# A change to a kernel

A Trainium2 kernel in Tile for eight cores. Each change is traced through the code before it is run; then its result is given, and at the end why.

## The reference

~~~python
import numpy as np
import jax
import jax.numpy as jnp
def _softmax(x, axis=-1):
    return jax.nn.softmax(x, axis=axis)
def _gelu(x):
    return jax.nn.gelu(x, approximate=True)
def _silu(x):
    return jax.nn.silu(x)
def _sigmoid(x):
    return jax.nn.sigmoid(x)
def _layernorm(x, axis=-1, eps=1e-05):
    m = jnp.mean(x, axis=axis, keepdims=True)
    v = jnp.var(x, axis=axis, keepdims=True)
    return (x - m) / jnp.sqrt(v + eps)
def _scatter_add(tgt, idx, src, axis=0):
    return tgt.at[idx].add(src)
def _segment_sum(src, seg, n):
    return jax.ops.segment_sum(src, seg, n)
kernel_name = 'mk_rec_standalone_d1_rec_r8_b4fa67'
def setup_float32(seed: int=0):
    np.random.seed(seed)
    _w = jnp.asarray
    def _rec_inputs():
        import jax
        import jax.numpy as jnp
        _rk = jax.random.key(0)
        r_x = -9.29491e-05 + 1.00016 * jax.random.normal(jax.random.fold_in(_rk, 1), (2048, 39, 64), jnp.float32)
        return r_x
    r_x = _rec_inputs()
    def _L0_rec_setup():
        import jax, jax.numpy as jnp
        import numpy as np
        key = jax.random.key(0)
        ks = jax.random.split(key, 4)
        B, F, D, A = (256, 39, 64, 64)
        x = jax.random.normal(ks[0], (B, F, D), dtype=jnp.float32)
        W_w = jax.random.normal(ks[1], (D, A), dtype=jnp.float32) * (1.0 / np.sqrt(D))
        b_w = jnp.zeros((A,), dtype=jnp.float32)
        W_h = jax.random.normal(ks[2], (A,), dtype=jnp.float32) * (1.0 / np.sqrt(A))
        b_h = jnp.zeros((1,), dtype=jnp.float32)
        W_p = jax.random.normal(ks[3], (D, 1), dtype=jnp.float32) * (1.0 / np.sqrt(D))
        b_p = jnp.zeros((1,), dtype=jnp.float32)
        return {'x': x, 'W_w': W_w, 'b_w': b_w, 'W_h': W_h, 'b_h': b_h, 'W_p': W_p, 'b_p': b_p}
    _L0_rec_all = _L0_rec_setup()
    _L0_rec_in = {k: v for k, v in _L0_rec_all.items() if k in ('W_w', 'b_w', 'W_h', 'b_h', 'W_p', 'b_p')}
    del _L0_rec_all
    return {'r_x': r_x, 'L0_rec_W_w': _L0_rec_in['W_w'], 'L0_rec_b_w': _L0_rec_in['b_w'], 'L0_rec_W_h': _L0_rec_in['W_h'], 'L0_rec_b_h': _L0_rec_in['b_h'], 'L0_rec_W_p': _L0_rec_in['W_p'], 'L0_rec_b_p': _L0_rec_in['b_p']}
def reference_float32(r_x, L0_rec_W_w, L0_rec_b_w, L0_rec_W_h, L0_rec_b_h, L0_rec_W_p, L0_rec_b_p):
    import jax
    import jax.numpy as jnp
    def _L0_rec_ref(x, W_w, b_w, W_h, b_h, W_p, b_p):
        import jax, jax.numpy as jnp
        import numpy as np
        B, F, D = x.shape
        row, col = np.triu_indices(F, k=1)
        ip = x[:, row, :] * x[:, col, :]
        hidden = jax.nn.relu(jnp.einsum('bpd,da->bpa', ip, W_w) + b_w)
        logits = jnp.einsum('bpa,a->bp', hidden, W_h) + b_h[0]
        a = jax.nn.softmax(logits, axis=1)[:, :, None]
        pooled = jnp.sum(a * ip, axis=1)
        return pooled @ W_p + b_p
    y = _L0_rec_ref(r_x, L0_rec_W_w, L0_rec_b_w, L0_rec_W_h, L0_rec_b_h, L0_rec_W_p, L0_rec_b_p)
    return y
_drawn_inputs = setup_float32
def setup_float32(seed=0):
    import zlib
    import numpy as np
    out = dict(_drawn_inputs(seed))
    spreads = {'L0_rec_b_w': (0.0, 0.1)}
    factors = {}
    for name, (base, spread) in spreads.items():
        noise = np.random.default_rng([zlib.crc32(name.encode()), seed]).standard_normal(out[name].shape)
        drawn = base * np.exp(spread * noise) if base else spread * noise
        out[name] = jnp.asarray(drawn.astype(out[name].dtype))
    for name, factor in factors.items():
        out[name] = (out[name] * factor).astype(out[name].dtype)
    return out
def setup_inputs():
    return {k: jnp.asarray(v).astype(jnp.bfloat16) for k, v in setup_float32(0).items()}
def reference(**inputs):
    out = reference_float32(**{k: v.astype(jnp.float32) for k, v in inputs.items()})
    return jax.tree.map(lambda v: v.astype(jnp.bfloat16), out)
~~~

## The kernel

This version passes the check below.

~~~python
import numpy as np
import concourse.bass as bass
from concourse import mybir
from concourse.masks import make_identity
BF = mybir.dt.bfloat16
F32 = mybir.dt.float32
AF = mybir.ActivationFunctionType
ALU = mybir.AluOpType
AX = mybir.AxisListType
F = 39
D = 64
S = 128
ROW = F
NP = 741
UP = 8
NU = (NP + UP - 1) // UP
TU = 3
TP = UP * TU
NT = (NP + TP - 1) // TP
NB = 10
NH = 8
SEGU = 32
FX = 58
def input_shard_spec():
    return {"r_x": (("core_a", "core_b", "hbm"), None, None)}
def unit_pairs(u):
    return u * UP, min(NP, u * UP + UP)
def tile_pieces(t):
    a, b = t * TP, min(NP, t * TP + TP)
    out = []
    while a < b:
        e = min(b, (a // ROW + 1) * ROW)
        out.append((a, e))
        a = e
    return out
def plan():
    ops = []
    LAT = 260
    seg_of = lambda u: u // SEGU
    nseg = (NU + SEGU - 1) // SEGU
    free = dict(PE=3000, ACT=3000, DVE=3000, POOL=3000)
    tile_eng = {}
    piece_done = {}
    ip_ready = [None] * NU
    dve_q, pool_q = [], []
    next_dve, pool_cur = 0, None
    main_next = 0
    bufs = dict(A0=0, A1=0, D=0)
    relu_q = dict(ACT=[], DVE=[])
    relu_done = {}
    g_todo, lg_todo = [], []
    g_done_t, lg_done_t = [None] * NU, [None] * NU
    seg_cnt = [0] * nseg
    seg_need = [2 * len([u for u in range(NU) if seg_of(u) == s]) for s in range(nseg)]
    seg_open_t = [0] + [None] * (nseg - 1)
    seg_pe_done = [None] * nseg
    evac = {}
    misc = dict(ACT=[], DVE=[])
    tile_units = lambda t: [u for u in range(t * TU, min(NU, t * TU + TU))]
    def tile_free(t):
        if t < NB:
            return True
        return all(g_done_t[u] is not None for u in tile_units(t - NB))
    def ip_cost(eng, n):
        return (66 + 64 * n) / 0.96 if eng == "DVE" else 128 * n * 1.96 + 90
    def finish_tile_piece(t, a, e, when):
        for p in range(a, e):
            piece_done[p] = when + LAT
        for u in tile_units(t):
            if ip_ready[u] is None:
                x, y = unit_pairs(u)
                if all(p in piece_done for p in range(x, y)):
                    ip_ready[u] = max(piece_done[p] for p in range(x, y))
    state = dict(dve_pieces=[], pool_pieces=[], assigned=0)
    assigned = set()
    def lookahead(t):
        n = 0
        u = main_next
        while u < NU and ip_ready[u] is not None and ip_ready[u] <= t + 300:
            n += 1
            u += 1
        return n
    def maybe_seg_done(s, when):
        if seg_cnt[s] == seg_need[s]:
            seg_pe_done[s] = when + LAT
            if s < nseg - 1:
                def mk(bank):
                    def cb(w):
                        evac[(s, bank)] = w
                        if (s, 0) in evac and (s, 1) in evac:
                            r = max(evac[(s, 0)], evac[(s, 1)]) + LAT
                            seg_open_t[s + 1] = r
                            def after_max(w2):
                                def after_exp(w3, h):
                                    misc["DVE"].append((w3 + LAT, ("ttr", s, h), 420, None, 5))
                                for h in (0, 1):
                                    misc["ACT"].append((w2 + LAT, ("exp", s, h), 420, (lambda h: (lambda w3: after_exp(w3, h)))(h), 5))
                            misc["DVE"].append((r, ("max", s), 850, after_max, 5))
                    return cb
                misc["ACT"].append((seg_pe_done[s], ("evac", s, 0), 500, mk(0), 0))
                misc["DVE"].append((seg_pe_done[s], ("evac", s, 1), 620, mk(1), 0))
    t = 3000
    while True:
        done = main_next == NU and not g_todo and not lg_todo and all(x is not None for x in lg_done_t) and not misc["ACT"] and not misc["DVE"]
        if done:
            break
        assert t < 400000, "planner stuck"
        if free["POOL"] <= t:
            if not state["pool_pieces"]:
                base = max(next_dve, main_next // TU)
                cand = None
                for k in range(max(base + 2, 2), min(NT, base + 8)):
                    if k not in assigned and tile_free(k):
                        cand = k
                        break
                if cand is not None and cand < NT - 2:
                    assigned.add(cand)
                    tile_eng[cand] = "POOL"
                    state["pool_pieces"] = [(cand, a, e) for a, e in tile_pieces(cand)]
            if state["pool_pieces"]:
                k, a, e = state["pool_pieces"].pop(0)
                d = ip_cost("POOL", e - a)
                ops.append((t, "POOL", ("ip", k, a, e)))
                free["POOL"] = t + d
                finish_tile_piece(k, a, e, t + d)
        if free["ACT"] <= t:
            pick = None
            for i, m in enumerate(misc["ACT"]):
                if m[0] <= t:
                    pick = i
                    break
            if pick is not None:
                m = misc["ACT"].pop(pick)
                ops.append((t, "ACT", m[1]))
                free["ACT"] = t + m[2]
                if m[3]:
                    m[3](t + m[2])
            elif relu_q["ACT"] and relu_q["ACT"][0][0] <= t:
                r, u, b = relu_q["ACT"].pop(0)
                n = unit_pairs(u)[1] - unit_pairs(u)[0]
                d = (173 + 128 * n) / 1.2
                ops.append((t, "ACT", ("relu", u, b)))
                free["ACT"] = t + d
                bufs[b] = t + d + LAT
                relu_done[u] = t + d + LAT
                lg_todo.append(u)
        if free["DVE"] <= t:
            pick = None
            for i, m in enumerate(misc["DVE"]):
                if m[0] <= t and (m[4] == 0 or lookahead(t) >= 2):
                    pick = i
                    break
            la = lookahead(t)
            can_ip = bool(state["dve_pieces"])
            if not can_ip:
                k = next_dve
                while k in assigned:
                    k += 1
                if k < NT and tile_free(k):
                    can_ip = True
            relu_ok = relu_q["DVE"] and relu_q["DVE"][0][0] <= t
            if pick is not None:
                m = misc["DVE"].pop(pick)
                ops.append((t, "DVE", m[1]))
                free["DVE"] = t + m[2]
                if m[3]:
                    m[3](t + m[2])
            elif relu_ok and (la >= 2 or not can_ip):
                r, u, b = relu_q["DVE"].pop(0)
                n = unit_pairs(u)[1] - unit_pairs(u)[0]
                d = (120 + 128 * n) / 0.96
                ops.append((t, "DVE", ("relu", u, b)))
                free["DVE"] = t + d
                bufs[b] = t + d + LAT
                relu_done[u] = t + d + LAT
                lg_todo.append(u)
            elif can_ip and la < 9:
                if not state["dve_pieces"]:
                    while next_dve in assigned:
                        next_dve += 1
                    assigned.add(next_dve)
                    tile_eng[next_dve] = "DVE"
                    state["dve_pieces"] = [(next_dve, a, e) for a, e in tile_pieces(next_dve)]
                k, a, e = state["dve_pieces"].pop(0)
                d = ip_cost("DVE", e - a)
                ops.append((t, "DVE", ("ip", k, a, e)))
                free["DVE"] = t + d
                finish_tile_piece(k, a, e, t + d)
        if free["PE"] <= t:
            did = False
            u = main_next
            if u < NU and ip_ready[u] is not None and ip_ready[u] <= t:
                b = None
                if bufs["A0"] is not None and bufs["A0"] <= t:
                    b = "A0"
                elif bufs["A1"] is not None and bufs["A1"] <= t:
                    b = "A1"
                elif bufs["D"] is not None and bufs["D"] <= t and u < NU - 2:
                    b = "D"
                if b is not None:
                    ops.append((t, "PE", ("main", u, b)))
                    free["PE"] = t + 290
                    bufs[b] = None
                    relu_q["DVE" if b == "D" else "ACT"].append((t + 290 + LAT, u, b))
                    main_next += 1
                    g_todo.append(u)
                    did = True
            if not did:
                for q, kind, dn in ((lg_todo, "lg", lg_done_t), (g_todo, "g", g_done_t)):
                    for u in q:
                        s = seg_of(u)
                        if seg_open_t[s] is None or seg_open_t[s] > t:
                            continue
                        if kind == "lg" and relu_done[u] > t:
                            continue
                        n = unit_pairs(u)[1] - unit_pairs(u)[0]
                        d = n * 27
                        ops.append((t, "PE", (kind, u)))
                        free["PE"] = t + d
                        dn[u] = t + d
                        q.remove(u)
                        seg_cnt[s] += 1
                        maybe_seg_done(s, t + d)
                        did = True
                        break
                    if did:
                        break
        t += 20
    return ops, t
def kernel(tc, ins, outs):
    nc = tc.nc
    x, Ww, bw = ins["r_x"], ins["L0_rec_W_w"], ins["L0_rec_b_w"]
    Wh, Wp, bp = ins["L0_rec_W_h"], ins["L0_rec_W_p"], ins["L0_rec_b_p"]
    nseg = (NU + SEGU - 1) // SEGU
    ops, _ = plan()
    with tc.sbuf_pool(name="sb", bufs=1) as sb, tc.psum_pool(name="ps", bufs=1) as ps:
        xs = sb.tile([S, 2, F, D], BF, name="xs")
        xT = sb.tile([128, FX, S], BF, name="xT")
        ident = sb.tile([128, 128], BF, name="ident")
        identf = sb.tile([128, 128], F32, name="identf")
        ww = sb.tile([128, D], BF, name="ww")
        whp = sb.tile([128, 2], BF, name="whp")
        b16 = sb.tile([128, 1], BF, name="b16")
        bias = sb.tile([128, 1], F32, name="bias")
        bp16 = sb.tile([128, 1], BF, name="bp16")
        bpf = sb.tile([128, 1], F32, name="bpf")
        ipt = [sb.tile([128, TP * S], BF, name=f"ip{k}") for k in range(NB)]
        hid = [sb.tile([128, UP * S], BF, name=f"hid{k}") for k in range(NH)]
        SEGP = SEGU * UP
        lg = [sb.tile([128, 2, 2, SEGP], F32, name=f"lg{k}") for k in range(nseg - 1)]
        E = sb.tile([128, 2, SEGP], F32, name="E")
        scr = sb.tile([128, 2, SEGP], F32, name="scr")
        nm = sb.tile([128, nseg, 2], F32, name="nm")
        sm = sb.tile([128, nseg, 2], F32, name="sm")
        num = sb.tile([128, nseg, 2], F32, name="num")
        PB = {k: ps.tile([128, UP * S], F32, name=f"P{k}") for k in ("A0", "A1", "D")}
        R = [ps.tile([128, 512], F32, name=f"R{k}") for k in (0, 1)]
        xv = x[:, :, :].rearrange("(h s) f d -> s h f d", s=S)
        groups = [(0, 13), (13, 26), (26, 39)]
        nc.sync.dma_start(out=xs[:, :, 0:13, :], in_=xv[:, :, 0:13, :])
        nc.scalar.dma_start(out=xs[:, :, 13:26, :], in_=xv[:, :, 13:26, :])
        nc.sync.dma_start(out=xs[:, :, 26:39, :], in_=xv[:, :, 26:39, :])
        for b in (0, 64):
            nc.gpsimd.dma_start(out=ww[b:b + 64, :], in_=Ww[:, :])
            nc.gpsimd.dma_start(out=whp[b:b + 64, 0:1], in_=Wh[:].rearrange("(a o) -> a o", o=1))
            nc.gpsimd.dma_start(out=whp[b:b + 64, 1:2], in_=Wp[:, :])
            nc.gpsimd.dma_start(out=b16[b:b + 64, :], in_=bw[:].rearrange("(a o) -> a o", o=1))
        nc.gpsimd.dma_start(out=bp16[0:2, :], in_=bp[:].rearrange("(a o) -> a o", o=1).to_broadcast([2, 1]))
        make_identity(nc, ident[:])
        make_identity(nc, identf[:])
        nc.vector.tensor_copy(bias[:], b16[:])
        nc.vector.tensor_copy(bpf[0:2, :], bp16[0:2, :])
        slots = [(PB["A0"], 0), (PB["A0"], 8), (PB["A1"], 0), (PB["A1"], 8), (PB["D"], 0)]
        for k, (P, off) in enumerate(slots):
            f0, f1 = 8 * k, min(F, 8 * k + 8)
            pv = P[:].bitcast(BF).rearrange("p (f s) -> p f s", s=S)
            for f in range(f0, f1):
                for h in (0, 1):
                    nc.tensor.transpose(pv[64 * h:64 * h + 64, off + f - f0, :], xs[:, h, f, :], ident[:])
            src = pv[:, off:off + f1 - f0, :]
            (nc.vector.tensor_copy if k % 2 == 0 else nc.scalar.copy)(xT[:, f0:f1, :], src)
        nc.sync.dma_start(out=xT[:, F:FX, :], in_=xT[:, 0:FX - F, :])
        def lgview(base, h, c0, nch):
            raise NotImplementedError
        def emit(eng, op):
            kind = op[0]
            if kind == "ip":
                _, k, a, e = op
                dl = a // ROW + 1
                i0, n = a % ROW, e - a
                o = (a - k * TP) * S
                en = nc.vector if eng == "DVE" else nc.gpsimd
                en.tensor_tensor(
                    ipt[k % NB][:, o:o + n * S],
                    xT[:, i0:i0 + n, :].rearrange("p f s -> p (f s)"),
                    xT[:, i0 + dl:i0 + dl + n, :].rearrange("p f s -> p (f s)"),
                    ALU.mult,
                )
            elif kind == "main":
                _, u, b = op
                a, e = unit_pairs(u)
                src = ipt[(u // TU) % NB]
                for q in range(2):
                    n = min(4, e - a - 4 * q)
                    if n <= 0:
                        continue
                    o = (u % TU) * UP * S + q * 512
                    for half in (0, 1):
                        rt = 64 * half
                        lo = 64 * (half ^ q)
                        for c in (0, 32):
                            nc.tensor.matmul(
                                PB[b][lo + c:lo + c + 32, q * 512:q * 512 + n * S],
                                ww[rt:rt + 64, c:c + 32],
                                src[rt:rt + 64, o:o + n * S],
                                start=True, stop=True,
                            )
            elif kind == "relu":
                _, u, b = op
                n = unit_pairs(u)[1] - unit_pairs(u)[0]
                parts = [(0, n * S, 128)]
                dst, src = hid[u % NH], PB[b]
                if eng == "ACT":
                    nc.scalar.activation(dst[:, 0:n * S], src[:, 0:n * S], AF.Relu, bias=bias[:])
                else:
                    nc.vector.tensor_scalar(dst[:, 0:n * S], src[:, 0:n * S], bias[:], 0.0, ALU.add, ALU.max)
            elif kind in ("lg", "g"):
                _, u = op
                a, e = unit_pairs(u)
                base = a - (u // SEGU) * SEGP
                for p in range(e - a):
                    for rt in (0, 1):
                        for j in range(4):
                            if kind == "lg":
                                w = hid[u % NH][64 * rt:64 * rt + 64, p * S + 32 * j:p * S + 32 * j + 32]
                                col = base + p
                            else:
                                o = (u % TU) * UP * S + p * S + 32 * j
                                w = ipt[(u // TU) % NB][64 * rt:64 * rt + 64, o:o + 32]
                                col = SEGP + base + p
                            nc.tensor.matmul(
                                R[rt][32 * j:32 * j + 32, col:col + 1], w,
                                whp[64 * rt:64 * rt + 64, (0 if kind == "lg" else 1):(1 if kind == "lg" else 2)],
                                start=True, stop=True,
                            )
            elif kind == "evac":
                _, s, bank = op
                en = nc.scalar.copy if eng == "ACT" else nc.vector.tensor_copy
                en(lg[s][:, bank, :, :].rearrange("p k n -> p (k n)"), R[bank][:])
            elif kind == "max":
                _, s = op
                v = lg[s][:, :, 0, :].rearrange("p b (m q k) -> p b m q k", q=2, k=4)
                for h in (0, 1):
                    nc.vector.tensor_tensor(scr[:, h, 0:128].rearrange("p (m k) -> p m k", k=4), v[:, h, :, 0, :], v[:, 1 - h, :, 1, :], ALU.max)
                nc.vector.tensor_reduce(nm[:, s, :], scr[:, :, 0:128], AX.X, ALU.max, negate=True)
            elif kind == "exp":
                _, s, h = op
                src = half_view(lg[s], h)
                nc.scalar.activation(E[:, h, :].rearrange("p (m q k) -> p m q k", q=2, k=4), src, AF.Exp, bias=nm[:, s, h:h + 1], accum_out=sm[:, s, h:h + 1])
            elif kind == "ttr":
                _, s, h = op
                nc.vector.tensor_tensor_reduce(scr[:, h, :], E[:, h, :], lg[s][:, h, 1, :], 1.0, 0.0, ALU.mult, ALU.add, num[:, s, h:h + 1])
            else:
                raise AssertionError(op)
        def half_view(t, h):
            v = t[:, h, 0, :].rearrange("p (m q k) -> p m q k", q=2, k=4)
            o = t[:, 1 - h, 0, :].rearrange("p (m q k) -> p m q k", q=2, k=4)
            ap = [list(z) for z in v.ap]
            bank = o.offset - v.offset
            ap[2][0] = ap[2][0] + bank
            return bass.AP(tensor=v.tensor, offset=v.offset, ap=ap)
        with tc.manual_schedule(engines={mybir.EngineType.PE, mybir.EngineType.Activation, mybir.EngineType.DVE, mybir.EngineType.Pool}):
            for _, eng, op in ops:
                emit(eng, op)
            s = nseg - 1
            n0 = NP - s * SEGP
            ncp = (n0 + 7) // 8 * 8
            ll = sb.tile([128, 2, 2, SEGP], F32, name="ll")
            nc.vector.memset(ll[:, :, 0, n0:ncp], -3.0e38)
            nc.vector.memset(ll[:, :, 1, n0:ncp], 0.0)
            for k in (0, 1):
                en = nc.scalar.copy if k == 0 else nc.vector.tensor_copy
                en(ll[:, k, :, 0:n0], R[k][:].rearrange("p (t n) -> p t n", t=2)[:, :, 0:n0])
            v = ll[:, :, 0, 0:ncp].rearrange("p b (m q k) -> p b m q k", q=2, k=4)
            for h in (0, 1):
                nc.vector.tensor_tensor(scr[:, h, 0:ncp // 2].rearrange("p (m k) -> p m k", k=4), v[:, h, :, 0, :], v[:, 1 - h, :, 1, :], ALU.max)
            nc.vector.tensor_reduce(nm[:, s, :], scr[:, :, 0:ncp // 2], AX.X, ALU.max, negate=True)
            for h in (0, 1):
                hv = half_view(ll, h)[:, 0:ncp // 8, :, :]
                nc.scalar.activation(E[:, h, 0:ncp].rearrange("p (m q k) -> p m q k", q=2, k=4), hv, AF.Exp, bias=nm[:, s, h:h + 1], accum_out=sm[:, s, h:h + 1])
                nc.vector.tensor_tensor_reduce(scr[:, h, 0:ncp], E[:, h, 0:ncp], ll[:, h, 1, 0:ncp], 1.0, 0.0, ALU.mult, ALU.add, num[:, s, h:h + 1])
            nmm = sb.tile([128, 2], F32, name="nmm")
            wgt = sb.tile([128, nseg, 2], F32, name="wgt")
            tot = sb.tile([128, 2, 2], F32, name="tot")
            rec = sb.tile([128, 2], F32, name="rec")
            y = sb.tile([128, 2], F32, name="y")
            nc.vector.tensor_reduce(nmm[:], nm[:].rearrange("p s h -> p h s"), AX.X, ALU.min)
            for h in (0, 1):
                nc.scalar.activation(wgt[:, :, h], nm[:, :, h], AF.Exp, bias=nmm[:, h:h + 1], scale=-1.0)
            for q, src in ((0, sm), (1, num)):
                nc.vector.tensor_mul(src[:], src[:], wgt[:])
                nc.vector.tensor_reduce(tot[:, q, :], src[:].rearrange("p s h -> p h s"), AX.X, ALU.add)
            nc.vector.reciprocal(rec[:], tot[:, 0, :])
            nc.vector.tensor_mul(y[:], tot[:, 1, :], rec[:])
            yT = PB["A0"][0:2, 0:128]
            nc.tensor.transpose(yT, y[:], identf[:])
            mine = sb.tile([2, S], BF, name="mine")
            every = sb.tile([2, 8, S], BF, name="every")
            nc.vector.tensor_scalar(mine[:], yT, bpf[0:2, :], None, ALU.add)
        with tc.collective(replica_groups=[list(range(8))], shared_outs=[every[:]], sems=1) as cc:
            (recv,) = cc.sems
            cc.remote_dma_broadcast_einops(every[:], mine[:], remote_sem=recv, repeat="R p f -> S p R f")
            cc.wait_inc(recv, 16, acquire=[every[:]])
        nc.sync.dma_start(out=outs[0][:, :].rearrange("(r h s) o -> h r (s o)", r=8, h=2), in_=every[:])
~~~

## The check

Each version is built for the chip and then run in the instruction-level simulator with its race detector on. The run must end, and the outputs must be finite and agree with the reference within bounds. A version can fail by a data race, a semaphore race, a deadlock, NaN or inf, wrong values, a read of memory that it has not written, or a refusal by the build. The simulator fills memory that was never written with NaN and refuses most reads of bytes that still belong to an earlier tile. Tile gives a tile its slot at its first write; tiles of one tag take their slots in the order in which the code first writes them, while other ready work may be reordered; a deadlock over slots is found when the kernel is built. The race detector takes semaphore waits and drains, with what follows from them, as order. Queue order serves between TensorE's matmuls and transposes, except in the row-tile case below; on another engine it does not order a compute instruction's write after an earlier compute instruction's read, whatever the distance. It also counts as data races, when nothing orders them, two engines on one PSUM bank and 32-partition quadrant, reads included; two matmuls from different row tiles of one tiling mode into one bank and quadrant; and two Pool instructions in which different Q7 cores both read or both write the same 16 partitions, the cores being counted from each operand's start partition. A wait on an engine's compute instruction covers its earlier compute instructions. Most reads of SBUF or PSUM bytes last written under another tensor's name are refused, padding included.

## Change 1, to the kernel above

~~~diff
--- before.py
+++ after.py
@@ -17,9 +17,10 @@
 TU = 3
 TP = UP * TU
 NT = (NP + TP - 1) // TP
-NB = 10
-NH = 8
+NB = 14
+NH = 18
 SEGU = 32
+NSEG = (NU + SEGU - 1) // SEGU
 FX = 58
 def input_shard_spec():
     return {"r_x": (("core_a", "core_b", "hbm"), None, None)}
@@ -35,195 +36,133 @@
     return out
 def plan():
     ops = []
-    LAT = 260
-    seg_of = lambda u: u // SEGU
-    nseg = (NU + SEGU - 1) // SEGU
-    free = dict(PE=3000, ACT=3000, DVE=3000, POOL=3000)
-    tile_eng = {}
-    piece_done = {}
-    ip_ready = [None] * NU
-    dve_q, pool_q = [], []
-    next_dve, pool_cur = 0, None
-    main_next = 0
+    LAT = 220
+    T0 = 3000
+    free = dict(PE=T0, ACT=T0, DVE=T0, POOL=T0)
+    piece_done, ip_ready = {}, [None] * NU
     bufs = dict(A0=0, A1=0, D=0)
     relu_q = dict(ACT=[], DVE=[])
-    relu_done = {}
-    g_todo, lg_todo = [], []
-    g_done_t, lg_done_t = [None] * NU, [None] * NU
-    seg_cnt = [0] * nseg
-    seg_need = [2 * len([u for u in range(NU) if seg_of(u) == s]) for s in range(nseg)]
-    seg_open_t = [0] + [None] * (nseg - 1)
-    seg_pe_done = [None] * nseg
-    evac = {}
-    misc = dict(ACT=[], DVE=[])
-    tile_units = lambda t: [u for u in range(t * TU, min(NU, t * TU + TU))]
-    def tile_free(t):
-        if t < NB:
-            return True
-        return all(g_done_t[u] is not None for u in tile_units(t - NB))
+    relu_done, lg_todo, lg_done = {}, [], [None] * NU
+    units_of_seg = [[u for u in range(NU) if u // SEGU == s] for s in range(NSEG)]
+    seg_left = [len(z) for z in units_of_seg]
+    seg_open = [0] + [None] * (NSEG - 1)
+    misc = dict(ACT=[], DVE=[], PE=[])
+    pieces = dict(DVE=[], POOL=[])
+    assigned = set()
+    st = dict(main=0, segs=0)
+    tile_units = lambda t: range(t * TU, min(NU, t * TU + TU))
+    def tile_free(k):
+        return k < NB or all(lg_done[u] is not None for u in tile_units(k - NB))
+    def hid_free(u):
+        return u < NH or lg_done[u - NH] is not None
     def ip_cost(eng, n):
         return (66 + 64 * n) / 0.96 if eng == "DVE" else 128 * n * 1.96 + 90
-    def finish_tile_piece(t, a, e, when):
+    def run_piece(eng, t):
+        k, a, e = pieces[eng].pop(0)
+        d = ip_cost(eng, e - a)
+        ops.append((t, eng, ("ip", k, a, e)))
+        free[eng] = t + d
         for p in range(a, e):
-            piece_done[p] = when + LAT
-        for u in tile_units(t):
-            if ip_ready[u] is None:
-                x, y = unit_pairs(u)
-                if all(p in piece_done for p in range(x, y)):
-                    ip_ready[u] = max(piece_done[p] for p in range(x, y))
-    state = dict(dve_pieces=[], pool_pieces=[], assigned=0)
-    assigned = set()
+            piece_done[p] = t + d + LAT
+        for u in tile_units(k):
+            x, y = unit_pairs(u)
+            if ip_ready[u] is None and all(p in piece_done for p in range(x, y)):
+                ip_ready[u] = max(piece_done[p] for p in range(x, y))
     def lookahead(t):
-        n = 0
-        u = main_next
+        u = st["main"]
         while u < NU and ip_ready[u] is not None and ip_ready[u] <= t + 300:
-            n += 1
             u += 1
-        return n
-    def maybe_seg_done(s, when):
-        if seg_cnt[s] == seg_need[s]:
-            seg_pe_done[s] = when + LAT
-            if s < nseg - 1:
-                def mk(bank):
-                    def cb(w):
-                        evac[(s, bank)] = w
-                        if (s, 0) in evac and (s, 1) in evac:
-                            r = max(evac[(s, 0)], evac[(s, 1)]) + LAT
-                            seg_open_t[s + 1] = r
-                            def after_max(w2):
-                                def after_exp(w3, h):
-                                    misc["DVE"].append((w3 + LAT, ("ttr", s, h), 420, None, 5))
-                                for h in (0, 1):
-                                    misc["ACT"].append((w2 + LAT, ("exp", s, h), 420, (lambda h: (lambda w3: after_exp(w3, h)))(h), 5))
-                            misc["DVE"].append((r, ("max", s), 850, after_max, 5))
-                    return cb
-                misc["ACT"].append((seg_pe_done[s], ("evac", s, 0), 500, mk(0), 0))
-                misc["DVE"].append((seg_pe_done[s], ("evac", s, 1), 620, mk(1), 0))
-    t = 3000
-    while True:
-        done = main_next == NU and not g_todo and not lg_todo and all(x is not None for x in lg_done_t) and not misc["ACT"] and not misc["DVE"]
-        if done:
-            break
+        return u - st["main"]
+    def close_segment(s, when):
+        left = dict(ev=2, ttr=2)
+        last = s == NSEG - 1
+        def ev(w):
+            left["ev"] -= 1
+            if left["ev"] == 0:
+                misc["PE"].append((w + LAT, ("tr", s), 1500, tr))
+        def tr(w):
+            for h in (0, 1):
+                misc["DVE"].append((w + LAT, ("max", s, h), 340, (lambda h: lambda w2: misc["ACT"].append((w2 + LAT, ("exp", s, h), 520, ex(h))))(h)))
+        def ex(h):
+            return lambda w3: misc["DVE"].append((w3 + LAT, ("ttr", s, h), 420, tt))
+        def tt(w):
+            left["ttr"] -= 1
+            if left["ttr"] == 0:
+                st["segs"] += 1
+                if not last:
+                    seg_open[s + 1] = w + LAT
+        misc["ACT"].append((when + LAT, ("evac", s, 0), 480, ev))
+        misc["DVE"].append((when + LAT, ("evac", s, 1), 600, ev))
+    def run_misc(eng, t):
+        for i, m in enumerate(misc[eng]):
+            if m[0] <= t:
+                misc[eng].pop(i)
+                ops.append((t, eng, m[1]))
+                free[eng] = t + m[2]
+                m[3](t + m[2])
+                return True
+        return False
+    def run_relu(eng, t):
+        _, u, b = relu_q[eng].pop(0)
+        n = unit_pairs(u)[1] - unit_pairs(u)[0]
+        d = (173 + 128 * n) / 1.2 if eng == "ACT" else (120 + 128 * n) / 0.96
+        ops.append((t, eng, ("relu", u, b)))
+        free[eng] = t + d
+        bufs[b] = t + d + LAT
+        relu_done[u] = t + d + LAT
+        lg_todo.append(u)
+    t = T0
+    while st["segs"] < NSEG:
         assert t < 400000, "planner stuck"
         if free["POOL"] <= t:
-            if not state["pool_pieces"]:
-                base = max(next_dve, main_next // TU)
-                cand = None
-                for k in range(max(base + 2, 2), min(NT, base + 8)):
+            if not pieces["POOL"]:
+                base = max(min(k for k in range(NT + 99) if k not in assigned), st["main"] // TU)
+                for k in range(max(base + 2, 2), min(NT - 1, base + 7)):
                     if k not in assigned and tile_free(k):
-                        cand = k
+                        assigned.add(k)
+                        pieces["POOL"] = [(k, a, e) for a, e in tile_pieces(k)]
                         break
-                if cand is not None and cand < NT - 2:
-                    assigned.add(cand)
-                    tile_eng[cand] = "POOL"
-                    state["pool_pieces"] = [(cand, a, e) for a, e in tile_pieces(cand)]
-            if state["pool_pieces"]:
-                k, a, e = state["pool_pieces"].pop(0)
-                d = ip_cost("POOL", e - a)
-                ops.append((t, "POOL", ("ip", k, a, e)))
-                free["POOL"] = t + d
-                finish_tile_piece(k, a, e, t + d)
-        if free["ACT"] <= t:
-            pick = None
-            for i, m in enumerate(misc["ACT"]):
-                if m[0] <= t:
-                    pick = i
-                    break
-            if pick is not None:
-                m = misc["ACT"].pop(pick)
-                ops.append((t, "ACT", m[1]))
-                free["ACT"] = t + m[2]
-                if m[3]:
-                    m[3](t + m[2])
-            elif relu_q["ACT"] and relu_q["ACT"][0][0] <= t:
-                r, u, b = relu_q["ACT"].pop(0)
-                n = unit_pairs(u)[1] - unit_pairs(u)[0]
-                d = (173 + 128 * n) / 1.2
-                ops.append((t, "ACT", ("relu", u, b)))
-                free["ACT"] = t + d
-                bufs[b] = t + d + LAT
-                relu_done[u] = t + d + LAT
-                lg_todo.append(u)
-        if free["DVE"] <= t:
-            pick = None
-            for i, m in enumerate(misc["DVE"]):
-                if m[0] <= t and (m[4] == 0 or lookahead(t) >= 2):
-                    pick = i
-                    break
+            if pieces["POOL"]:
+                run_piece("POOL", t)
+        if free["ACT"] <= t and not run_misc("ACT", t):
+            if relu_q["ACT"] and relu_q["ACT"][0][0] <= t and hid_free(relu_q["ACT"][0][1]):
+                run_relu("ACT", t)
+        if free["DVE"] <= t and not run_misc("DVE", t):
             la = lookahead(t)
-            can_ip = bool(state["dve_pieces"])
-            if not can_ip:
-                k = next_dve
-                while k in assigned:
-                    k += 1
-                if k < NT and tile_free(k):
-                    can_ip = True
-            relu_ok = relu_q["DVE"] and relu_q["DVE"][0][0] <= t
-            if pick is not None:
-                m = misc["DVE"].pop(pick)
-                ops.append((t, "DVE", m[1]))
-                free["DVE"] = t + m[2]
-                if m[3]:
-                    m[3](t + m[2])
-            elif relu_ok and (la >= 2 or not can_ip):
-                r, u, b = relu_q["DVE"].pop(0)
-                n = unit_pairs(u)[1] - unit_pairs(u)[0]
-                d = (120 + 128 * n) / 0.96
-                ops.append((t, "DVE", ("relu", u, b)))
-                free["DVE"] = t + d
-                bufs[b] = t + d + LAT
-                relu_done[u] = t + d + LAT
-                lg_todo.append(u)
-            elif can_ip and la < 9:
-                if not state["dve_pieces"]:
-                    while next_dve in assigned:
-                        next_dve += 1
-                    assigned.add(next_dve)
-                    tile_eng[next_dve] = "DVE"
-                    state["dve_pieces"] = [(next_dve, a, e) for a, e in tile_pieces(next_dve)]
-                k, a, e = state["dve_pieces"].pop(0)
-                d = ip_cost("DVE", e - a)
-                ops.append((t, "DVE", ("ip", k, a, e)))
-                free["DVE"] = t + d
-                finish_tile_piece(k, a, e, t + d)
+            if not pieces["DVE"]:
+                k = min(k for k in range(NT + 99) if k not in assigned)
+                if k < NT and tile_free(k) and la < 9:
+                    assigned.add(k)
+                    pieces["DVE"] = [(k, a, e) for a, e in tile_pieces(k)]
+            if relu_q["DVE"] and relu_q["DVE"][0][0] <= t and hid_free(relu_q["DVE"][0][1]) and (la >= 2 or not pieces["DVE"]):
+                run_relu("DVE", t)
+            elif pieces["DVE"]:
+                run_piece("DVE", t)
         if free["PE"] <= t:
-            did = False
-            u = main_next
+            u = st["main"]
+            b = None
             if u < NU and ip_ready[u] is not None and ip_ready[u] <= t:
-                b = None
-                if bufs["A0"] is not None and bufs["A0"] <= t:
-                    b = "A0"
-                elif bufs["A1"] is not None and bufs["A1"] <= t:
-                    b = "A1"
-                elif bufs["D"] is not None and bufs["D"] <= t and u < NU - 2:
-                    b = "D"
-                if b is not None:
-                    ops.append((t, "PE", ("main", u, b)))
-                    free["PE"] = t + 290
-                    bufs[b] = None
-                    relu_q["DVE" if b == "D" else "ACT"].append((t + 290 + LAT, u, b))
-                    main_next += 1
-                    g_todo.append(u)
-                    did = True
-            if not did:
-                for q, kind, dn in ((lg_todo, "lg", lg_done_t), (g_todo, "g", g_done_t)):
-                    for u in q:
-                        s = seg_of(u)
-                        if seg_open_t[s] is None or seg_open_t[s] > t:
-                            continue
-                        if kind == "lg" and relu_done[u] > t:
-                            continue
-                        n = unit_pairs(u)[1] - unit_pairs(u)[0]
-                        d = n * 27
-                        ops.append((t, "PE", (kind, u)))
-                        free["PE"] = t + d
-                        dn[u] = t + d
-                        q.remove(u)
-                        seg_cnt[s] += 1
-                        maybe_seg_done(s, t + d)
-                        did = True
+                for c in ("A0", "A1", "D"):
+                    if bufs[c] is not None and bufs[c] <= t and (c != "D" or u < NU - 2):
+                        b = c
                         break
-                    if did:
+            if b is not None:
+                ops.append((t, "PE", ("main", u, b)))
+                free["PE"] = t + 290
+                bufs[b] = None
+                relu_q["DVE" if b == "D" else "ACT"].append((t + 290 + LAT, u, b))
+                st["main"] += 1
+            elif not run_misc("PE", t):
+                for u in lg_todo:
+                    s = u // SEGU
+                    if seg_open[s] is not None and seg_open[s] <= t and relu_done[u] <= t:
+                        ops.append((t, "PE", ("lgg", u)))
+                        free["PE"] = t + 290
+                        lg_done[u] = t + 290
+                        lg_todo.remove(u)
+                        seg_left[s] -= 1
+                        if seg_left[s] == 0:
+                            close_segment(s, t + 290)
                         break
         t += 20
     return ops, t
@@ -231,7 +170,6 @@
     nc = tc.nc
     x, Ww, bw = ins["r_x"], ins["L0_rec_W_w"], ins["L0_rec_b_w"]
     Wh, Wp, bp = ins["L0_rec_W_h"], ins["L0_rec_W_p"], ins["L0_rec_b_p"]
-    nseg = (NU + SEGU - 1) // SEGU
     ops, _ = plan()
     with tc.sbuf_pool(name="sb", bufs=1) as sb, tc.psum_pool(name="ps", bufs=1) as ps:
         xs = sb.tile([S, 2, F, D], BF, name="xs")
@@ -240,36 +178,33 @@
         identf = sb.tile([128, 128], F32, name="identf")
         ww = sb.tile([128, D], BF, name="ww")
         whp = sb.tile([128, 2], BF, name="whp")
+        hot = sb.tile([128, 2, 64], BF, name="hot")
         b16 = sb.tile([128, 1], BF, name="b16")
         bias = sb.tile([128, 1], F32, name="bias")
         bp16 = sb.tile([128, 1], BF, name="bp16")
         bpf = sb.tile([128, 1], F32, name="bpf")
         ipt = [sb.tile([128, TP * S], BF, name=f"ip{k}") for k in range(NB)]
         hid = [sb.tile([128, UP * S], BF, name=f"hid{k}") for k in range(NH)]
-        SEGP = SEGU * UP
-        lg = [sb.tile([128, 2, 2, SEGP], F32, name=f"lg{k}") for k in range(nseg - 1)]
-        E = sb.tile([128, 2, SEGP], F32, name="E")
-        scr = sb.tile([128, 2, SEGP], F32, name="scr")
-        nm = sb.tile([128, nseg, 2], F32, name="nm")
-        sm = sb.tile([128, nseg, 2], F32, name="sm")
-        num = sb.tile([128, nseg, 2], F32, name="num")
+        rs = sb.tile([128, 2, 512], F32, name="rs")
+        E = sb.tile([128, 2, 256], F32, name="E")
+        scr = sb.tile([128, 2, 256], F32, name="scr")
+        nm = sb.tile([128, NSEG, 2], F32, name="nm")
+        sm = sb.tile([128, NSEG, 2], F32, name="sm")
+        num = sb.tile([128, NSEG, 2], F32, name="num")
         PB = {k: ps.tile([128, UP * S], F32, name=f"P{k}") for k in ("A0", "A1", "D")}
-        R = [ps.tile([128, 512], F32, name=f"R{k}") for k in (0, 1)]
+        R = ps.tile([128, 2, 512], F32, name="R")
         xv = x[:, :, :].rearrange("(h s) f d -> s h f d", s=S)
-        groups = [(0, 13), (13, 26), (26, 39)]
-        nc.sync.dma_start(out=xs[:, :, 0:13, :], in_=xv[:, :, 0:13, :])
-        nc.scalar.dma_start(out=xs[:, :, 13:26, :], in_=xv[:, :, 13:26, :])
-        nc.sync.dma_start(out=xs[:, :, 26:39, :], in_=xv[:, :, 26:39, :])
+        make_identity(nc, ident[:])
+        nc.sync.dma_start(out=xs[:, :, 0:8, :], in_=xv[:, :, 0:8, :])
+        nc.scalar.dma_start(out=xs[:, :, 8:24, :], in_=xv[:, :, 8:24, :])
+        nc.sync.dma_start(out=xs[:, :, 24:39, :], in_=xv[:, :, 24:39, :])
         for b in (0, 64):
-            nc.gpsimd.dma_start(out=ww[b:b + 64, :], in_=Ww[:, :])
+            nc.sync.dma_start(out=ww[b:b + 64, :], in_=Ww[:, :])
+            nc.gpsimd.dma_start(out=b16[b:b + 64, :], in_=bw[:].rearrange("(a o) -> a o", o=1))
             nc.gpsimd.dma_start(out=whp[b:b + 64, 0:1], in_=Wh[:].rearrange("(a o) -> a o", o=1))
             nc.gpsimd.dma_start(out=whp[b:b + 64, 1:2], in_=Wp[:, :])
-            nc.gpsimd.dma_start(out=b16[b:b + 64, :], in_=bw[:].rearrange("(a o) -> a o", o=1))
         nc.gpsimd.dma_start(out=bp16[0:2, :], in_=bp[:].rearrange("(a o) -> a o", o=1).to_broadcast([2, 1]))
-        make_identity(nc, ident[:])
-        make_identity(nc, identf[:])
-        nc.vector.tensor_copy(bias[:], b16[:])
-        nc.vector.tensor_copy(bpf[0:2, :], bp16[0:2, :])
+        nc.vector.memset(hot[:], 0.0)
         slots = [(PB["A0"], 0), (PB["A0"], 8), (PB["A1"], 0), (PB["A1"], 8), (PB["D"], 0)]
         for k, (P, off) in enumerate(slots):
             f0, f1 = 8 * k, min(F, 8 * k + 8)
@@ -280,8 +215,21 @@
             src = pv[:, off:off + f1 - f0, :]
             (nc.vector.tensor_copy if k % 2 == 0 else nc.scalar.copy)(xT[:, f0:f1, :], src)
         nc.sync.dma_start(out=xT[:, F:FX, :], in_=xT[:, 0:FX - F, :])
-        def lgview(base, h, c0, nch):
-            raise NotImplementedError
+        nc.vector.tensor_copy(bias[:], b16[:])
+        nc.vector.tensor_copy(hot[:, :, 31], whp[:])
+        nc.vector.tensor_copy(bpf[0:2, :], bp16[0:2, :])
+        make_identity(nc, identf[:])
+        order = [op[1] for _, _, op in ops if op[0] == "lgg"]
+        seg_first = {s: min(i for i, u in enumerate(order) if u // SEGU == s) for s in range(NSEG)}
+        seg_last = {s: max(i for i, u in enumerate(order) if u // SEGU == s) for s in range(NSEG)}
+        pos = {u: i for i, u in enumerate(order)}
+        def half_logits(h, nk):
+            v = R[:, h, :].rearrange("p (k n) -> p k n", n=128)
+            e, o = v[:, :, 0:nk], R[:, 1 - h, :].rearrange("p (k n) -> p k n", n=128)[:, :, 32:32 + nk]
+            ap = [list(z) for z in e.ap]
+            return bass.AP(tensor=e.tensor, offset=e.offset, ap=[ap[0], [o.offset - e.offset, 2]] + ap[1:])
+        def half_g(h):
+            return R[:, h, :].rearrange("p (k n) -> p k n", n=128)[:, :, 64:128]
         def emit(eng, op):
             kind = op[0]
             if kind == "ip":
@@ -302,12 +250,9 @@
                 src = ipt[(u // TU) % NB]
                 for q in range(2):
                     n = min(4, e - a - 4 * q)
-                    if n <= 0:
-                        continue
                     o = (u % TU) * UP * S + q * 512
                     for half in (0, 1):
-                        rt = 64 * half
-                        lo = 64 * (half ^ q)
+                        rt, lo = 64 * half, 64 * (half ^ q)
                         for c in (0, 32):
                             nc.tensor.matmul(
                                 PB[b][lo + c:lo + c + 32, q * 512:q * 512 + n * S],
@@ -317,80 +262,59 @@
                             )
             elif kind == "relu":
                 _, u, b = op
-                n = unit_pairs(u)[1] - unit_pairs(u)[0]
-                parts = [(0, n * S, 128)]
+                n = (unit_pairs(u)[1] - unit_pairs(u)[0]) * S
                 dst, src = hid[u % NH], PB[b]
                 if eng == "ACT":
-                    nc.scalar.activation(dst[:, 0:n * S], src[:, 0:n * S], AF.Relu, bias=bias[:])
+                    nc.scalar.activation(dst[:, 0:n], src[:, 0:n], AF.Relu, bias=bias[:])
                 else:
-                    nc.vector.tensor_scalar(dst[:, 0:n * S], src[:, 0:n * S], bias[:], 0.0, ALU.add, ALU.max)
-            elif kind in ("lg", "g"):
+                    nc.vector.tensor_scalar(dst[:, 0:n], src[:, 0:n], bias[:], 0.0, ALU.add, ALU.max)
+            elif kind == "lgg":
                 _, u = op
                 a, e = unit_pairs(u)
-                base = a - (u // SEGU) * SEGP
-                for p in range(e - a):
-                    for rt in (0, 1):
-                        for j in range(4):
-                            if kind == "lg":
-                                w = hid[u % NH][64 * rt:64 * rt + 64, p * S + 32 * j:p * S + 32 * j + 32]
-                                col = base + p
-                            else:
-                                o = (u % TU) * UP * S + p * S + 32 * j
-                                w = ipt[(u // TU) % NB][64 * rt:64 * rt + 64, o:o + 32]
-                                col = SEGP + base + p
+                s, k = u // SEGU, u % SEGU
+                for q in range(2):
+                    n = min(4, e - a - 4 * q) * S
+                    for w, src, o in ((0, hid[u % NH], q * 512), (1, ipt[(u // TU) % NB], (u % TU) * UP * S + q * 512)):
+                        ct = 64 * w + 32 * q
+                        for rt in (0, 1):
                             nc.tensor.matmul(
-                                R[rt][32 * j:32 * j + 32, col:col + 1], w,
-                                whp[64 * rt:64 * rt + 64, (0 if kind == "lg" else 1):(1 if kind == "lg" else 2)],
-                                start=True, stop=True,
+                                R[ct:ct + 32, rt, 0:n],
+                                hot[64 * rt:64 * rt + 64, w, 31 - k:63 - k],
+                                src[64 * rt:64 * rt + 64, o:o + n],
+                                start=pos[u] == seg_first[s], stop=pos[u] == seg_last[s],
                             )
             elif kind == "evac":
                 _, s, bank = op
-                en = nc.scalar.copy if eng == "ACT" else nc.vector.tensor_copy
-                en(lg[s][:, bank, :, :].rearrange("p k n -> p (k n)"), R[bank][:])
-            elif kind == "max":
-                _, s = op
-                v = lg[s][:, :, 0, :].rearrange("p b (m q k) -> p b m q k", q=2, k=4)
-                for h in (0, 1):
-                    nc.vector.tensor_tensor(scr[:, h, 0:128].rearrange("p (m k) -> p m k", k=4), v[:, h, :, 0, :], v[:, 1 - h, :, 1, :], ALU.max)
-                nc.vector.tensor_reduce(nm[:, s, :], scr[:, :, 0:128], AX.X, ALU.max, negate=True)
-            elif kind == "exp":
+                (nc.scalar.copy if eng == "ACT" else nc.vector.tensor_copy)(rs[:, bank, :], R[:, bank, :])
+            elif kind == "tr":
+                for bank in (0, 1):
+                    for k in range(4):
+                        nc.tensor.transpose(R[:, bank, 128 * k:128 * k + 128], rs[:, bank, 128 * k:128 * k + 128], identf[:])
+            else:
                 _, s, h = op
-                src = half_view(lg[s], h)
-                nc.scalar.activation(E[:, h, :].rearrange("p (m q k) -> p m q k", q=2, k=4), src, AF.Exp, bias=nm[:, s, h:h + 1], accum_out=sm[:, s, h:h + 1])
-            elif kind == "ttr":
-                _, s, h = op
-                nc.vector.tensor_tensor_reduce(scr[:, h, :], E[:, h, :], lg[s][:, h, 1, :], 1.0, 0.0, ALU.mult, ALU.add, num[:, s, h:h + 1])
-            else:
-                raise AssertionError(op)
-        def half_view(t, h):
-            v = t[:, h, 0, :].rearrange("p (m q k) -> p m q k", q=2, k=4)
-            o = t[:, 1 - h, 0, :].rearrange("p (m q k) -> p m q k", q=2, k=4)
-            ap = [list(z) for z in v.ap]
-            bank = o.offset - v.offset
-            ap[2][0] = ap[2][0] + bank
-            return bass.AP(tensor=v.tensor, offset=v.offset, ap=ap)
-        with tc.manual_schedule(engines={mybir.EngineType.PE, mybir.EngineType.Activation, mybir.EngineType.DVE, mybir.EngineType.Pool}):
+                nk = min(SEGU, NU - s * SEGU)
+                if kind == "max":
+                    if s == NSEG - 1 and h == 0:
+                        n1 = NP - (NU - 1) * UP - 4
+                        for bank in (0, 1):
+                            v = R[:, bank, :].rearrange("p (k n) -> p k n", n=128)
+                            nc.vector.memset(v[:, n1:4, 32 + nk - 1], -3.0e38)
+                    nc.vector.tensor_reduce(nm[:, s, h:h + 1], half_logits(h, nk), AX.XYZ, ALU.max, negate=True)
+                elif kind == "exp":
+                    dst = E[:, h, :].rearrange("p (k q n) -> p q k n", q=2, k=4)[:, :, :, 0:nk]
+                    nc.scalar.activation(dst, half_logits(h, nk), AF.Exp, bias=nm[:, s, h:h + 1], accum_out=sm[:, s, h:h + 1])
+                elif kind == "ttr":
+                    src = E[:, h, :].rearrange("p (k n) -> p k n", k=4)
+                    dst = scr[:, h, :].rearrange("p (k n) -> p k n", k=4)
+                    nc.vector.tensor_tensor_reduce(dst, src, half_g(h), 1.0, 0.0, ALU.mult, ALU.add, num[:, s, h:h + 1])
+                else:
+                    raise AssertionError(op)
+        ET = mybir.EngineType
+        with tc.manual_schedule(engines={ET.PE, ET.Activation, ET.DVE, ET.Pool}):
             for _, eng, op in ops:
                 emit(eng, op)
-            s = nseg - 1
-            n0 = NP - s * SEGP
-            ncp = (n0 + 7) // 8 * 8
-            ll = sb.tile([128, 2, 2, SEGP], F32, name="ll")
-            nc.vector.memset(ll[:, :, 0, n0:ncp], -3.0e38)
-            nc.vector.memset(ll[:, :, 1, n0:ncp], 0.0)
-            for k in (0, 1):
-                en = nc.scalar.copy if k == 0 else nc.vector.tensor_copy
-                en(ll[:, k, :, 0:n0], R[k][:].rearrange("p (t n) -> p t n", t=2)[:, :, 0:n0])
-            v = ll[:, :, 0, 0:ncp].rearrange("p b (m q k) -> p b m q k", q=2, k=4)
-            for h in (0, 1):
-                nc.vector.tensor_tensor(scr[:, h, 0:ncp // 2].rearrange("p (m k) -> p m k", k=4), v[:, h, :, 0, :], v[:, 1 - h, :, 1, :], ALU.max)
-            nc.vector.tensor_reduce(nm[:, s, :], scr[:, :, 0:ncp // 2], AX.X, ALU.max, negate=True)
-            for h in (0, 1):
-                hv = half_view(ll, h)[:, 0:ncp // 8, :, :]
-                nc.scalar.activation(E[:, h, 0:ncp].rearrange("p (m q k) -> p m q k", q=2, k=4), hv, AF.Exp, bias=nm[:, s, h:h + 1], accum_out=sm[:, s, h:h + 1])
-                nc.vector.tensor_tensor_reduce(scr[:, h, 0:ncp], E[:, h, 0:ncp], ll[:, h, 1, 0:ncp], 1.0, 0.0, ALU.mult, ALU.add, num[:, s, h:h + 1])
             nmm = sb.tile([128, 2], F32, name="nmm")
-            wgt = sb.tile([128, nseg, 2], F32, name="wgt")
+            wgt = sb.tile([128, NSEG, 2], F32, name="wgt")
             tot = sb.tile([128, 2, 2], F32, name="tot")
             rec = sb.tile([128, 2], F32, name="rec")
             y = sb.tile([128, 2], F32, name="y")
~~~

### Trace

**Step 1, the hunks.**
- Constants: `NB` goes 10→14, `NH` 8→18, and `NSEG` is new.
- `plan()` is rewritten. "lg" and "g" merge into "lgg", "tr" is new on PE, "max" is split per half, and `hid_free` is added.
- Tiles: `hot` and `rs` are added, `lg` is removed, `E` and `scr` stay 256 wide, and the two `R` tiles become one `[128, 2, 512]`.
- Loads: x is split 8/16/15, `ww` moves to the sync queue, and `identf` is built later.
- `emit`: "lgg" accumulates one-hot rows. "evac" goes to `rs`, "tr" transposes back into `R`, and max/exp/ttr read PSUM.
- Tail: `ll` and its block are removed.

**Step 2, space.** NP=741 gives NU=93, NT=31, NSEG=3 with 32, 32 and 29 units. The large tiles are 14·6144 + 18·2048 + 9984 + 14848 + 4096 + 2·2048, about 156 KB, far below 208 KiB. In PSUM each `PB` tile takes 4096 B, so three take 6 banks, and `R` takes 4096 B, or 2 banks. Eight in all, and `R[:, rt, :]` is exactly one bank.

**Step 3, does the planner order each reuse, and can it stick?** Emission follows the op list, so a wrong order there would give wrong data. A `main` needs `ip_ready[u] <= t`, set by pieces already appended. A relu is queued by its main, and `bufs[b] = None` holds the buffer until that relu is emitted. "lgg" needs `relu_done[u] <= t`. A relu for u=18 needs `lg_done[0]` to be set, hence lgg 0 already appended. `tile_free(14)` needs lgg of units 0..2, whose mains come earlier still.

Sticking: while segment 1 is closed, up to 18 relus can fill `hid` and three mains fill `bufs`. The smallest unfinished unit v has v−18 finished and heads its relu queue, since mains are issued in ascending order. Segment closing needs only misc work, and PE reaches `run_misc` when no buffer is free. The loop ends when the third segment's second ttr is emitted. No cycle: every dependency points backwards in one list.

**Step 4, one-hot weights.** `hot` is zeroed and then column 31 is written from `whp`, so `hot[.., w, 31 - k:63 - k]` has its live column at index k. For k=0 the slice is 31:63, for k=31 it is 0:32, both inside 64. Unit k fills row k and adds zeros to the other 31 rows. All 128 partitions of `whp` are loaded by the two `b` trips.

**Step 5, accumulation and written-bits.** Targets are `R[ct:ct + 32, rt, 0:n]` with ct = 64w+32q: eight distinct bank × quadrant pairs, each with one group. The Trainium skill's PSUM page says a first matmul clears its whole bank in the quadrants it writes, so no group clears another's bits. Could two row tiles meet in one bank and quadrant? `rt` chooses the bank, so row tile 0 only writes bank 0 and row tile 64 only bank 1. Start and stop follow `order`, and segments cannot interleave because of `seg_open`.

Last unit, u=92: 5 pairs, n=512 for q=0 and 128 for q=1. Columns 128:512 are still written by the other 28 units, and row 28 there holds 0. Removing `if n <= 0` is harmless since every unit has at least 5 pairs.

**Step 6, halves.** `lo = 64 * (half ^ q)` puts half h of q=1 on the other hidden block. Thus logits of half h sit in bank h for q=0 and bank 1−h for q=1, while g of half h sits in bank h for both. After the transpose a free index is k·128 + 64w + 32q + unit. `half_logits` takes 0:nk from bank h and 32:32+nk from bank 1−h; `half_g` takes 64:128 of bank h. All three match.

**Step 7, the transpose.** "evac" copies all 512 columns and 128 partitions, all written. `rs`, `identf` and `R` are fp32. PE overwrites each bank of `R` only after that bank's evac, a dependency through `rs`. The four transposes per bank use disjoint columns and none accumulates. The next segment's first matmul carries start, on full 512-column units.

**Step 8, reads in PSUM.** For h=1 the second logits dimension has step 32−512 = −480 with count 2. Elements start at 512 and at 32, inside the tile. Later steps are element steps within the partition, so this is a legal two-bank read; three free dims fit. `tensor_tensor_reduce` has one PSUM input, `half_g`, within the VectorE limit. `memset` into PSUM is fp32.

**Step 9, collisions.** Can `max` h=1 on VectorE and `exp` h=0 on ScalarE touch both banks at once? Nothing in the data forbids it, and the same holds for `ttr` h=0 against `exp` h=1. Reads against reads count as collisions. But `R` is one tile, and Tile serializes any same-bank pair of two engines within a tensor; all of these go through `e.tensor`. The remaining doubt is whether the tracker spans a negative step correctly, which no printed line shows. The two evacs use different banks.

**Step 10, last segment's mask.** n1 = 741−736−4 = 1, nk = 29, so the mask is k 1..3 at column 32+28 = 60 in both banks. That is the missing pairs of unit 92. It is emitted at h=0, which is appended and picked before h=1. Exp of about −3e38 gives 0, and the matching g is 0.

**Step 11, stale `E`.** In segment 2 `exp` writes 0:29 of each 32; ttr reads all 64 per k. Slots 29..31 were written in segments 0 and 1, under the same name and finite, and their g rows are zero. `scr` is only an output now.

**Step 12, remaining places.** Transposes read f groups of 8, covered by loads 0:8, 8:24, 24:39. `bias`, `bpf` and `identf` are written before their uses in code. `sm`, `nm` and `num` are filled for all three s before the tail. `hid`, `E` and `rs` reuse crosses engines, and Tile tracks it.

**Step 13, weighing.** Values, bits and space close. The riskiest access is the two-bank `half_logits` read on ScalarE beside VectorE reads; the single tile `R = ps.tile([128, 2, 512], F32, name="R")` closes it by bank serialization. A collision there would be the likeliest failure. The forecast is a pass.

Verdict before the run: it passes the check (chance of passing: 77 in 100).

### Result

The version passed the check.

## Why change 1 passed

A near version gave wrong values:

~~~text
AssertionError: relative error 2.552213e-01 > 2e-2
assert 0.25522127344109663 < 0.02
~~~

From that version to this one:

~~~diff
--- before.py
+++ after.py
@@ -18,6 +18,6 @@
 TP = UP * TU
 NT = (NP + TP - 1) // TP
-NB = 10
-NH = 8
+NB = 14
+NH = 18
 SEGU = 32
 NSEG = (NU + SEGU - 1) // SEGU
@@ -54,4 +54,6 @@
     def tile_free(k):
         return k < NB or all(lg_done[u] is not None for u in tile_units(k - NB))
+    def hid_free(u):
+        return u < NH or lg_done[u - NH] is not None
     def ip_cost(eng, n):
         return (66 + 64 * n) / 0.96 if eng == "DVE" else 128 * n * 1.96 + 90
@@ -124,5 +126,5 @@
                 run_piece("POOL", t)
         if free["ACT"] <= t and not run_misc("ACT", t):
-            if relu_q["ACT"] and relu_q["ACT"][0][0] <= t:
+            if relu_q["ACT"] and relu_q["ACT"][0][0] <= t and hid_free(relu_q["ACT"][0][1]):
                 run_relu("ACT", t)
         if free["DVE"] <= t and not run_misc("DVE", t):
@@ -133,5 +135,5 @@
                     assigned.add(k)
                     pieces["DVE"] = [(k, a, e) for a, e in tile_pieces(k)]
-            if relu_q["DVE"] and relu_q["DVE"][0][0] <= t and (la >= 2 or not pieces["DVE"]):
+            if relu_q["DVE"] and relu_q["DVE"][0][0] <= t and hid_free(relu_q["DVE"][0][1]) and (la >= 2 or not pieces["DVE"]):
                 run_relu("DVE", t)
             elif pieces["DVE"]:
~~~

The easiest place to break is reuse of `hid[u % NH]`. `emit` follows the planner's list, and Tile orders accesses as that code writes them. A relu listed before the "lgg" of unit u−NH is therefore honoured as the earlier write, and that "lgg" reads another unit's hidden values: finite, race-free, wrong.

Transposing back into `R` and reading max, exp and ttr from it lengthens the time in which "lgg" stalls. `seg_open[s + 1]` is now set only after evac, "tr", both max, exp and ttr. By the planner's own costs this is about 5220 ns with nothing else queued (the two exp run one after the other on ACT), against 1140 ns before (260+620+260). Meanwhile mains and relus continue at roughly 1000 ns per unit on ACT and 1190 ns on DVE.

The near version had `NH = 8` and no test before `run_relu`; `tile_free` alone let relus run up to about 30 units ahead. Its relative error of 0.255 fits overwritten hidden tiles; the message names no unit, so which ones were overwritten is not shown. Here `return u < NH or lg_done[u - NH] is not None`, tested on both engines, lists the reader first, and `NH = 18` leaves room to run ahead.

The passing kernel before the change also had `NH = 8` and no test. Only the timing of its plan, with the shorter stall, protected it. The rule comes from the code.

The trace in hindsight. The forecast was right. Step 3 decided it: "A relu for u=18 needs `lg_done[0]`" is the condition that the near version lacks, and its argument that the loop cannot stick holds. No step that bears on the verdict is false; step 9 is loose in saying that all the reads go through `e.tensor`, since `half_g` slices `R` directly, which is the same tensor. Step 13 ranked the `half_logits` bank overlap as the greatest risk, whereas the near version failed on the `hid` order. Step 9 left open whether the negative step is tracked across both banks, which no printed line shows; the pass reports no collision in the simulator and settles nothing for the chip.

To carry over. When a hand-written planner lists instructions that Tile then orders as listed, check that each reuse of a rotating buffer is listed after its last reader, above all when a change lengthens the stall of that reader.
